# A change to a kernel

A Trainium2 kernel in raw Bass. Each change is traced through the code before it is run; then its result is given, and at the end why.

## The inputs

From the reference program:

~~~python
kernel_name = 'mk_sandwich_d1_jaxref_r4_061a62'
~~~

The reference program's inputs, by name, type and shape:

~~~text
L0_attn_hidden_states: float32 [2, 1024, 512]
L0_attn_w_qkv: float32 [512, 1536]
L0_attn_b_qkv: float32 [1536]
L0_attn_w_proj: float32 [512, 512]
L0_attn_b_proj: float32 [512]
L0_ffn_gate_w: float32 [8, 512]
L0_ffn_w1: float32 [8, 352, 512]
L0_ffn_w2: float32 [8, 512, 352]
L0_ffn_w3: float32 [8, 352, 512]
L0_ffn_sw1: float32 [352, 512]
L0_ffn_sw2: float32 [512, 352]
L0_ffn_sw3: float32 [352, 512]
L0_ffn_expert_bias: float32 [8]
~~~

## The kernel

This version passes the check below. Parts that the changes do not touch are left out, as marked.

~~~python
import math
from contextlib import ExitStack
import numpy as np
import concourse.bass as bass
from concourse import mybir
F32 = mybir.dt.float32
F32R = mybir.dt.float32r
BF16 = mybir.dt.bfloat16
U32 = mybir.dt.uint32
ALU = mybir.AluOpType
ACT = mybir.ActivationFunctionType
P = 128
B, S, D = 2, 1024, 512
HEADS, HD = 16, 32
GROUPS = HEADS // 4
STEPS = B * GROUPS
DC = D // P
CH = 512
HALVES = S // CH
CHUNKS = B * HALVES
TT = CH // P
QT = S // P
HID = 352
MT = 3
MROWS = [128, 128, HID - 256]
E = 8
EPS = 1e-5
MASKED = -1e30
QMID = 256
def slopes():
    start = 2.0 ** (-2.0 ** (-(math.log2(HEADS) - 3)))
    return np.array([start * start ** i for i in range(HEADS)], np.float32)
# ... lines 33 to 48 left out
    def __init__(self, sem, per_turn):
        self.sem, self.per_turn, self.n, self.base = sem, per_turn, 0, 0
    def turn(self, index):
        assert self.n in (0, self.per_turn), self.n
        self.base, self.n = index * self.per_turn, 0
    def start(self, base):
        self.base, self.n = base, 0
    def post(self, ins):
        ins.then_inc(self.sem, 1)
        self.n += 1
    @property
    def count(self):
        return self.base + self.n
    def link(self, eng, ins):
        self.post(ins)
        eng.wait_ge(self.sem, self.count)
SCORE_UNITS = [(pair, qc, j) for pair in range(2) for qc in range(2) for j in range(4 * qc + 4)]
MAX_UNITS = [(h, i) for h in range(4) for k in range(QT // 2) for i in (QT - 1 - k, k)]
NS, NM = len(SCORE_UNITS), len(MAX_UNITS)
MAX_END = 0.79
def spread_maxima():
    work = [min(CH, CH * (qc + 1) - P * j) for _, qc, j in SCORE_UNITS]
    cost = [P * (i + 1) + P for _, i in MAX_UNITS]
    done, at, u = 0, [], 0
    for v in range(NS):
        share = sum(cost) * min(1, sum(work[:v + 1]) / (MAX_END * sum(work)))
        first = u
        while u < NM and done + cost[u] / 2 <= share:
            done, u = done + cost[u], u + 1
        at.append(range(first, u))
    assert u == NM
    return at
def max_bank(u):
    return 2 * (u % 2)
def score_bank(v, e):
    return 3 + (2 * v + e) % 3
MAX_AT = spread_maxima()
PROJ_AT = [5, 7, 8, 10]
ROOTS_AT = [15, 20]
SPLIT_AT = 21
MAX_BY = 1 + max(v for v in range(NS) if MAX_AT[v])
def group_of(v):
    pair, qc, _ = SCORE_UNITS[v]
    return 2 * pair + qc
GROUP_LAST = [max(v for v in range(NS) if group_of(v) == g) for g in range(4)]
GROUP_END = {v: group_of(v) for v in range(NS) if v == NS - 1 or group_of(v + 1) != group_of(v)}
FIRST = [("tr", 0), ("tr", 1), ("gate",), ("logits",)]
LAST_BODY = [("hidden", -1, 0), ("route",), ("hidden", -1, 1), ("scores",), ("hidden", -1, 2),
# ... lines 97 to 103 left out
BODY = list(LAST_BODY)
# ... lines 105 to 113 left out
TENANTS = ("tr", "gate", "logits", "hidden", "scores", "spread", "proj")
class Turns:
    def __init__(self, plan, units_before, k=0):
        self.plan, self.before = plan, units_before
        self.units = [u for u in plan if u[0] in TENANTS]
        assert len(self.units) % 2 == 0
    def slot(self, u):
        return self.units.index(u) % 2
    def bank(self, u):
        return 4 + 2 * self.slot(u)
    def used(self, u):
        return self.before + self.units.index(u) + 1
    def freed(self, u):
        return self.half(self.before) + self.units.index(u) // 2 + 1
    def half(self, n):
        return n // 2 if isinstance(n, int) else self.halved
    def with_half(self, halved):
        self.halved = halved
        return self
def units_in(plan):
    return len([u for u in plan if u[0] in TENANTS])
PRO_UNITS, BODY_UNITS = units_in(FIRST), units_in(BODY)
def first_turns():
    return Turns(FIRST, 0)
def body_turns(c, last):
    turns = Turns(LAST_BODY if last else BODY, PRO_UNITS + c * BODY_UNITS)
    return turns.with_half(PRO_UNITS // 2 + c * (BODY_UNITS // 2))
A_CHAIN = 3
NORM_AT = 3
C_CHAIN_FIRST = 6
C_CHAIN_PROLOGUE = 7
C_CHAIN_ROUTE = 6
C_CHAIN_FINAL = 3
def build(nc, x_in, wqkv, bqk, bv, wp, bp, gate, w1, w3, w2, sw1, sw3, sw2, eb,
          rel, pos, slp_in, ident_in, future_in, iota_in, out):
    ctx = ExitStack()
    with ctx:
        def sem(name):
            return ctx.enter_context(nc.semaphore(name))
        def place(stack, name, shape, dt):
            return stack.enter_context(nc.sbuf_tensor(name, shape, dt))
        qk_d = nc.dram_tensor("qk_split", (STEPS, 2, 2, P, S), F32, kind="Internal").ap()
        v_d = nc.dram_tensor("v_rows", (CHUNKS, CH, D), F32, kind="Internal").ap()
        att_d = nc.dram_tensor("attended", (CHUNKS, GROUPS, P, CH), F32, kind="Internal").ap()
        x1_d = nc.dram_tensor("after_attention", (CHUNKS, P, TT, D), F32, kind="Internal").ap()
        rec_d = nc.dram_tensor("one_over_sums", (STEPS, 4, S), F32, kind="Internal").ap()
        w13r = place(ctx, "w13r", [P, E, 2, DC, HID], BF16)
        w2r = place(ctx, "w2r", [P, E, MT, D], BF16)
        ident = place(ctx, "ident", [P, P], F32)
        identb = place(ctx, "identb", [P, P], BF16)
        future = place(ctx, "future", [P, P], BF16)
        pos_b = place(ctx, "pos_b", [P, 16], F32)
        slp = [place(ctx, f"slp{n}", [P, 4], F32) for n in range(2)]
        with ExitStack() as a:
            wraw = place(a, "wraw", [P, 2, DC, D], F32)
            x_a = place(a, "x_a", [P, TT, D], F32)
            xn_a = place(a, "xn_a", [P, TT, D], F32)
# ... lines 171 to 184 left out
        with ExitStack() as a:
            q_st0 = place(a, "q_st0", [P, 4, S], F32R)
            k_st0 = place(a, "k_st0", [P, 4, S], F32R)
            rel_b = place(a, "rel_b", [P, S], F32)
            v_st0 = place(a, "v_st0", [P, QT, P], F32)
            alibi = place(a, "alibi", [P, 2, S], F32)
            biased = place(a, "biased", [P, 2, S], F32)
            key_bias = [place(a, f"key_bias{n}", [P, 4, 8], F32) for n in range(2)]
            rowmax = place(a, "rowmax", [P, 4, QT], F32)
            shift = place(a, "shift", [P, 4, QT], F32)
            shift_hi = place(a, "shift_hi", [4 * QT, P], F32R)
            shift_lo = place(a, "shift_lo", [4 * QT, P], F32R)
            q_st = [q_st0, place(a, "q_st1", [P, 4, S], F32R)]
            k_st = [k_st0, place(a, "k_st1", [P, 4, S], F32R)]
            v_st = [v_st0, place(a, "v_st1", [P, QT, P], F32)]
            ones = place(a, "ones", [P, HD], F32)
            probs = place(a, "probs", [P, 3, 2, CH], F32)
            raw = place(a, "raw", [P, 2, HALVES, CH], F32)
            sums = place(a, "sums", [P, HD], F32)
            recips = place(a, "recips", [P, HD], F32)
        with ExitStack() as a:
            bp_c = place(a, "bp_c", [P, D], F32)
            x_c = place(a, "x_c", [P, TT, D], F32)
            y_c = place(a, "y_c", [P, TT, D], F32)
            s13_hi = place(a, "s13_hi", [P, 2, DC, HID], F32R)
            s13_lo = place(a, "s13_lo", [P, 2, DC, HID], F32R)
            xs = place(a, "xs", [P, 2, DC, CH], BF16)
            gr = place(a, "gr", [P, 2, MT, CH], BF16)
            st_c = place(a, "st_c", [P, TT, 6], F32)
            mv_c = place(a, "mv_c", [P, TT, 2], F32)
            var_c = place(a, "var_c", [P, TT], F32)
# ... lines 216 to 240 left out
            wp_c = place(a, "wp_c", [P, DC, D], F32)
            att_c = place(a, "att_c", [P, DC, CH], F32)
            rec_c = place(a, "rec_c", [P, 2, CH], F32)
        ps = ctx.enter_context(nc.psum_tensor("ps", [P, 8, 512], F32))
        wraw_third = [wraw[:, 0, :, :], wraw[:, 1, :, :], wraw_v[:, :, :]]
        xs_raw, gr_raw = (t.rearrange(pattern).bitcast(F32)[:, 0:DC * HID]
                          .rearrange("p (d n) -> p d n", d=DC)
# ... lines 248 to 262 left out
        a_xn = sem("a_xn")
# ... lines 264 to 266 left out
        a_mm = sem("a_mm")
        a_hi = sem("a_hi")
        a_ev = sem("a_ev")
        qk_stored = [sem(f"qk_stored{n}") for n in range(4)]
        v_stored = [sem(f"v_stored{n}") for n in range(4)]
        b_tab = sem("b_tab")
        b_init = sem("b_init")
        b_rows_init = sem("b_rows_init")
        b_in = [[sem(f"b_in{n}{pair}") for pair in range(2)] for n in range(2)]
        b_alibi = sem("b_alibi")
        b_kbias = sem("b_kbias")
        b_s1 = sem("b_s1")
        b_max = sem("b_max")
        b_shift = sem("b_shift")
        b_shT = sem("b_shT")
        b_shhi = sem("b_shhi")
        b_shlo = sem("b_shlo")
# ... lines 284 to 327 left out
        def wait_alone(eng, sem, value):
            eng.wait_ge(sem, value)
            eng.sem_inc(waited_alone, 1)
        @block.sync
        def _(sp):
# ... lines 333 to 350 left out
            for third in range(3):
                sp.dma_start(wraw_third[third], wq[:, :, third * D:(third + 1) * D]
                             ).then_inc(wraw_in[third], 16)
            sp.dma_start(pos_b[:, :], pos).then_inc(b_tab, 16)
            sp.dma_start(bqk_a[:, :], bqk).then_inc(biases_in, 16)
            sp.dma_start(bv_a[:, :], bv).then_inc(biases_in, 16)
            v_steps = v_d.rearrange("(b c) (j p) (g d) -> b g p (c j) d", b=B, p=P, d=P)
            def load_pair(it, par, pair):
                if not (isinstance(it, int) and it < 2):
                    sp.wait_ge(b_pv, (it - 2) * NS + (pair + 1) * NS // 2)
                heads = slice(2 * pair, 2 * pair + 2)
                for t, dst, halves in ((0, q_st[par], (0, 1, 0)), (1, k_st[par], (0, 0, 1))):
                    for r, l in enumerate(halves):
                        sp.dma_start(dst[HD * r:HD * (r + 1), heads, :].bitcast(F32),
                                     qk_d[it, t, l, 64 * pair:64 * (pair + 1), :]
                                     .rearrange("(h d) n -> d h n", d=HD)).then_inc(b_in[par][pair], 16)
                cols = slice(64 * pair, 64 * (pair + 1))
                sp.dma_start(v_st[par][:, :, cols], v_steps[it // GROUPS, it % GROUPS, :, :, cols]
                             ).then_inc(b_in[par][pair], 16)
                if pair == 0:
                    sp.dma_start(slp[par][:, :], slp_in[it % GROUPS]).then_inc(b_in[par][0], 16)
            def store_rows(it, par):
                if isinstance(it, int) and it == 0:
                    sp.wait_ge(b_rows_init, 1)
                sp.wait_ge(b_shhi, it + 1)
                sp.dma_start(q_st[par][96:97, :, :].bitcast(F32).rearrange("p h (i n) -> p (h i) n", n=P),
                             shift_hi[:, :].bitcast(F32)).then_inc(b_rows, 16)
                sp.wait_ge(b_shlo, it + 1)
                sp.dma_start(q_st[par][97:98, :, :].bitcast(F32).rearrange("p h (i n) -> p (h i) n", n=P),
                             shift_lo[:, :].bitcast(F32)).then_inc(b_rows, 16)
            def store_pair(it, pair):
                sp.wait_ge(b_raw, 4 * it + 2 * pair + 2)
                if pair == 0 and not (isinstance(it, int) and it == 0):
                    sp.wait_ge(b_rec, it)
                for e in range(2):
                    row = 64 * pair + HD * e
                    sp.dma_start(sums[row:row + HD, :],
                                 raw[64 + HD * e:65 + HD * e, pair, :, :]
                                 .rearrange("p c (m n) -> p (c m) n", n=HD)).then_inc(sums_moved, 16)
                sp.dma_start(att_by_step(it)[64 * pair:64 * (pair + 1)], raw[0:64, pair, :, :]
                             ).then_inc(att_stored[pair], 16)
            def store_recips(it):
                sp.wait_ge(b_rec, it + 1)
                sp.dma_start(rec_d[it].rearrange("h (m n) -> (h m) n", n=HD), recips[:, :]
                             ).then_inc(sums_moved, 16)
            def att_by_step(it):
                return att_d.rearrange("(b c) g p n -> b g p c n", c=HALVES)[it // GROUPS, it % GROUPS]
            def sp_step(it, par, more=True, maxima=True, scores=True, invert=True):
                if more:
                    if isinstance(it, int) and it == 0:
                        sp.wait_ge(a_mm, 12 * CHUNKS)
                    load_pair(it + 1, 1 - par, 0)
                if scores:
                    store_pair(it - 1, 0)
                if maxima:
# ... lines 406 to 414 left out
            sp.wait_ge(w_lo_done, 3)
            sp.wait_ge(a_xn, CHUNKS)
            sp.wait_ge(a_tr, CHUNKS * DC)
            for s in range(4):
# ... lines 419 to 435 left out
            def load_rec(c, r):
                for h in range(4):
                    sp.dma_start(rec_c[HD * h:HD * (h + 1), :, :],
                                 rec_chunks[c // HALVES, c % HALVES, 2 * r:2 * r + 2, h, :]
                                 .partition_broadcast(HD)
                                 ).then_inc(c_rec, 16)
            def load_att(c):
                sp.dma_start(att_c[:, :, :], att_d[c].rearrange("g p n -> p g n")).then_inc(c_att, 16)
# ... lines 444 to 493 left out
        def _(pool):
# ... lines 495 to 500 left out
                               ).then_inc(routed_in, 16)
                pool.dma_start(w2r[:, e, :, :], w2[e].rearrange("m p n -> p m n")
                               ).then_inc(routed_in, 16)
            pool.wait_ge(a_mm, 12 * CHUNKS)
            pool.memset(ones[:, :], 1.0).then_inc(b_init, 1)
            pool.wait_ge(b_tab, 32)
            def alibi_table(it, par, h):
                if not (isinstance(it, int) and it == 0 and h < 2):
                    wait_alone(pool, b_max, (it * 4 + h - 1) * QT)
                pool.tensor_scalar(alibi[:, h % 2, :], rel_b[:, :], slp[par][:, h:h + 1], None,
                                   ALU.mult).then_inc(b_alibi, 1)
            def tables(it, par, n):
                pool.wait_ge(b_in[par][0], 8 * 16 * (n + 1))
                for h in range(2):
                    alibi_table(it, par, h)
                if not (isinstance(it, int) and it < 2):
                    wait_alone(pool, b_exp, 2 * NS * (it - 1))
                for h in range(4):
                    last = pool.tensor_scalar(key_bias[par][:, h, :], pos_b[:, 0:8],
                                              slp[par][:, h:h + 1], None, ALU.mult)
                last.then_inc(b_kbias, 1)
                for h in range(2, 4):
                    alibi_table(it, par, h)
            tables(0, 0, 0)
            pool.wait_ge(b_alibi, 4)
            for n in range(2):
                pool.memset(q_st[n][96:128, :, :].bitcast(F32), 0.0)
                last = pool.memset(k_st[n][96:128, :, :].bitcast(F32), 1.0)
# ... lines 529 to 534 left out
            def normalise_heads(c):
                for g in range(GROUPS):
                    if g == 0:
                        wait_alone(pool, c_att, 16 * (c + 1))
                    if g % 2 == 0:
                        wait_alone(pool, c_rec, 16 * 4 * (2 * c + g // 2 + 1))
                    pool.tensor_tensor(att_c[:, g, :], att_c[:, g, :], rec_c[:, g % 2, :], ALU.mult
                                       ).then_inc(c_mul, 1)
# ... lines 543 to 545 left out
            def low_halves(c):
                for m in range(MT):
                    r = MROWS[m]
                    wait_alone(pool, c_ghi, c * MT + m + 1)
                    pool.tensor_tensor(g_lo[0:r, m, :], g_c[0:r, m, :], g_hi[0:r, m, :],
                                       ALU.subtract).then_inc(c_glo, 1)
# ... lines 552 to 569 left out
        def _(act):
            def split_w(third):
                act.wait_ge(wraw_in[third], 16)
                act.copy(wqkv_hi[:, :, third * D:(third + 1) * D], wraw_third[third]
                         ).then_inc(w_hi_done, 1)
            def root_a(c):
                act.wait_ge(a_var, c + 1)
                act.activation(std_a[:, :], var_a[:, :], ACT.Sqrt).then_inc(a_std, 1)
            def high_a(c):
                for d in range(DC):
                    act.wait_ge(a_tr, c * DC + d + 1)
                    if d == 0 and not (isinstance(c, int) and c == 0):
                        act.wait_ge(a_mm, c * 12)
                    act.copy(xT_hi_a[:, d, :], ps[:, d, :]).then_inc(a_xhi, 1)
# ... lines 584 to 620 left out
            def shift_rows(it):
                act.wait_ge(b_shT, it + 1)
                if not (isinstance(it, int) and it == 0):
                    act.wait_ge(b_rows, 32 * it)
                act.copy(shift_hi[:, :], ps[0:4 * QT, 0, 0:P]).then_inc(b_shhi, 1)
            def root(n):
                act.wait_ge(c_var, n)
                act.activation(std_c[:, :], var_c[:, :], ACT.Sqrt).then_inc(c_std, 1)
            def split_high(k):
                act.wait_ge(c_sraw[k], 16)
                act.copy(s13_hi[:, k, :, :], (xs_raw, gr_raw)[k]).then_inc(c_shi, 1)
            def copy_out(it, g):
                act.wait_ge(b_pv, it * NS + GROUP_LAST[g] + 1)
                if g % 2 == 0 and not (isinstance(it, int) and it == 0):
                    act.wait_ge(att_stored[g // 2], 16 * it)
                    if g == 0:
                        act.wait_ge(sums_moved, 16 * (5 * it - 1))
                act.copy(raw[:, g // 2, g % 2, :], ps[:, 6 + g % 2, :]).then_inc(b_raw, 1)
            def act_step(it, par, maxima=True, scores=True):
                for v in range(NS):
                    for n, at in enumerate(ROOTS_AT):
                        if not maxima and v == at:
                            root(n + 1)
                    if not maxima and v in (SPLIT_AT, SPLIT_AT + 1):
                        split_high(v - SPLIT_AT)
                    if scores:
                        exps(it - 1, 1 - par, v)
                        if v - 2 in GROUP_END:
                            copy_out(it - 1, GROUP_END[v - 2])
                    if v == MAX_BY + 1 and maxima:
                        shift_rows(it)
                if scores:
                    copy_out(it - 1, 3)
            act_step(0, 0, scores=False)
            for s in range(4):
                act.wait_ge(qk_stored[s], 16 * 2 * CHUNKS)
                act.wait_ge(v_stored[s], 16 * CHUNKS)
# ... lines 658 to 661 left out
            act_step(STEPS, 0, maxima=False)
            act.wait_ge(b_pv, STEPS * NS)
            act.copy(sel_c[0:HD, :], ident[0:HD, 0:E]).then_inc(c_sel, 1)
            act.copy(sel_c[HD:HD + E, :], ident[HD:HD + E, HD:HD + E]).then_inc(c_sel, 1)
            def act_units(w, c, nxt, roots):
                for u in w.plan:
# ... lines 668 to 716 left out
        def _(dve):
            ca = Chain(a_chain, A_CHAIN)
            cc = Chain(c_chain, None)
            def norm_a(c):
                ca.turn(c)
                wait_alone(dve, ax_in, 16 * (c + 1))
                for t in range(TT):
                    last = dve.bn_stats(st_a[:, t, :], x_a[:, t, :])
                ca.post(last)
                wait_alone(dve, a_chain, ca.count)
                for t in range(TT):
                    last = dve.bn_aggr(mv_a[:, t, :], st_a[:, t, :])
                ca.link(dve, last)
                dve.tensor_scalar(var_a[:, :], mv_a[:, :, 1], EPS, None, ALU.add).then_inc(a_var, 1)
                dve.wait_ge(a_std, c + 1)
                ca.link(dve, dve.reciprocal(rstd_a[:, :], std_a[:, :]))
                for t in range(TT):
                    last = dve.tensor_scalar(xn_a[:, t, :], x_a[:, t, :], mv_a[:, t, 0:1],
                                             rstd_a[:, t:t + 1], ALU.subtract, ALU.mult)
                last.then_inc(a_xn, 1)
            def low_a(c):
                for d in range(DC):
                    dve.wait_ge(a_xhi, c * DC + d + 1)
                    dve.tensor_tensor(xT_lo_a[:, d, :], ps[:, d, :], xT_hi_a[:, d, :],
                                      ALU.subtract).then_inc(a_xlo, 1)
            def split_w(third):
                dve.wait_ge(w_hi_done, third + 1)
                dve.tensor_tensor(wqkv_lo[:, :, third * D:(third + 1) * D], wraw_third[third],
                                  wqkv_hi[:, :, third * D:(third + 1) * D], ALU.subtract
                                  ).then_inc(w_lo_done, 1)
            def dve_a(c, last):
                for g in range(12):
                    slot = g % 4
                    if g < 8:
                        dve.wait_ge(a_hi, c * 8 + g + 1)
                        dve.scalar_tensor_tensor(
                            out=qk_out[:, slot, 1, :], in0=ps[:, 4 + slot, :],
                            scalar=bqk_a[:, g:g + 1], in1=qk_out[:, slot, 0, :],
                            op0=ALU.add, op1=ALU.subtract).then_inc(a_ev, 1)
                    else:
                        dve.wait_ge(a_mm, c * 12 + g + 1)
                        dve.tensor_tensor(v_out[:, slot, :], ps[:, 4 + slot, :], bv_a[:, :],
                                          ALU.add).then_inc(a_ev, 1)
                    if g == NORM_AT and not last:
                        norm_a(c + 1)
                if not last:
                    low_a(c + 1)
                    for slot in range(4):
                        dve.wait_ge(v_stored[slot], 16 * (c + 1))
# ... lines 766 to 770 left out
            with dve.Fori(0, CHUNKS - 1) as c:
                dve_a(c, False)
            dve_a(CHUNKS - 1, True)
            dve.wait_ge(b_tab, 32)
            def row_max(it, u):
                h, i = MAX_UNITS[u]
                width = P * (i + 1)
                if u % QT == 0:
                    dve.wait_ge(b_alibi, it * 4 + h + 1)
                if u == 0 and not (isinstance(it, int) and it == 0):
                    dve.wait_ge(b_shift, it)
                if not (isinstance(it, int) and it == 0 and u < 2):
                    dve.wait_ge(b_max, it * NM + u - 1)
                wait_alone(dve, b_s1, it * NM + u + 1)
                dve.tensor_tensor_reduce(
                    biased[:, u % 2, 0:width],
                    ps[:, max_bank(u):max_bank(u) + 2, :].rearrange("p a b -> p (a b)")[:, 0:width],
                    alibi[:, h % 2, S - width:S], 1.0, -3e38, ALU.add, ALU.max,
                    rowmax[:, h, i:i + 1]).then_inc(b_max, 1)
            def shifts(it, par):
                dve.wait_ge(b_max, it * NM + NM)
                if not (isinstance(it, int) and it == 0):
                    dve.wait_ge(b_shT, it)
                for h in range(4):
                    last = dve.scalar_tensor_tensor(
                        out=shift[:, h, :], in0=pos_b[:, 8:16], scalar=slp[par][:, h:h + 1],
                        in1=rowmax[:, h, :], op0=ALU.mult, op1=ALU.subtract)
                last.then_inc(b_shift, 1)
            def shift_low(it):
                dve.wait_ge(b_shhi, it + 1)
                dve.tensor_tensor(shift_lo[:, :], ps[0:4 * QT, 0, 0:P], shift_hi[:, :], ALU.subtract
                                  ).then_inc(b_shlo, 1)
            def invert_sums(it):
                dve.wait_ge(sums_moved, 16 * (5 * it + 4))
                dve.reciprocal(recips[:, :], sums[:, :]).then_inc(b_rec, 1)
            def dve_step(it, par, maxima=True):
                for v in range(NS):
                    if v == 4 and not (isinstance(it, int) and it < 2):
                        invert_sums(it - 2)
                    if maxima:
                        for u in MAX_AT[v]:
                            row_max(it, u)
                        if v == MAX_BY:
                            shifts(it, par)
                        if v == MAX_BY + 1:
                            shift_low(it)
            dve_step(0, 0)
            dve_step(1, 1)
            with dve.Fori(1, STEPS // 2) as n:
                dve_step(2 * n, 0)
                dve_step(2 * n + 1, 1)
            def split_low(k):
                dve.wait_ge(c_shi, k + 1)
                if k < 2:
                    dve.tensor_tensor(s13_lo[:, k, :, :], (xs_raw, gr_raw)[k], s13_hi[:, k, :, :],
                                      ALU.subtract).then_inc(c_slo, 1)
                else:
                    dve.tensor_tensor(s2_lo[:, :, :], g_c[:, :, :], s2_hi[:, :, :], ALU.subtract
                                      ).then_inc(c_slo, 1)
            def gathered(n):
                wait_alone(dve, c_chain, cc.count)
                for t in range(TT):
                    last = dve.bn_aggr(mv_c[:, t, :], st_c[:, t, :])
                cc.link(dve, last)
                dve.tensor_scalar(var_c[:, :], mv_c[:, :, 1], EPS, None, ALU.add).then_inc(c_var, 1)
            def inverted(n):
                dve.wait_ge(c_std, n)
                cc.link(dve, dve.reciprocal(rstd_c[:, :], std_c[:, :]))
            def normed(t, dst, src):
                return dve.tensor_scalar(dst, src, mv_c[:, t, 0:1], rstd_c[:, t:t + 1],
                                         ALU.subtract, ALU.mult)
# ... lines 842 to 967 left out
            def final(c, roots):
                dve.wait_ge(c_down, (c + 1) * (E + 1))
                for t in range(TT):
                    last = dve.bn_stats(st_c[:, t, :], ps[:, t, :])
                cc.post(last)
                gathered(TT)
                inverted(roots + 1)
                for t in range(TT):
                    last = normed(t, y_c[:, t, :], ps[:, t, :])
                last.then_inc(c_y, 1)
# ... lines 978 to 998 left out
        def _(pe):
            def split_product(dst, terms, start=True, stop=True):
                for n, (lhsT, rhs) in enumerate(terms):
                    last = pe.matmul(dst, lhsT, rhs, start=start and n == 0,
                                     stop=stop and n == len(terms) - 1)
                return last
            def transposes_a(c):
                pe.wait_ge(a_xn, c + 1)
                for d in range(DC):
                    for t in range(TT):
                        last = pe.transpose(ps[:, d, t * P:(t + 1) * P],
                                            xn_a[:, t, d * P:(d + 1) * P], ident[:, :])
                    last.then_inc(a_tr, 1)
            def pe_a(c, first, last):
                for g in range(12):
                    if g == 8 and not last:
                        transposes_a(c + 1)
                    if g % 4 == 0 and first:
                        pe.wait_ge(w_lo_done, g // 4 + 1)
                    if not (isinstance(c, int) and c == 0 and g < 4):
                        pe.wait_ge(a_ev, c * 12 + g - 3)
                    for d in range(DC):
                        if g == 0:
                            pe.wait_ge(a_xlo, c * DC + d + 1)
                        if g < 8:
                            hi, lo = (w[:, d, g * P:(g + 1) * P] for w in (wqkv_hi, wqkv_lo))
                            terms = [(hi, xT_hi_a[:, d, :]), (hi, xT_lo_a[:, d, :]),
                                     (lo, xT_hi_a[:, d, :])]
                        else:
                            t = g - 8
                            hi, lo = (w[:, d, t * P:(t + 1) * P] for w in (xT_hi_a, xT_lo_a))
                            terms = [(hi, wqkv_hi[:, d, 2 * D:]), (hi, wqkv_lo[:, d, 2 * D:]),
                                     (lo, wqkv_hi[:, d, 2 * D:])]
                        product = split_product(ps[:, 4 + g % 4, :], terms, start=d == 0,
                                                stop=d == DC - 1)
                    product.then_inc(a_mm, 1)
            pe.wait_ge(ident_loaded, 16)
            transposes_a(0)
            pe_a(0, True, False)
            with pe.Fori(1, CHUNKS - 1) as c:
                pe_a(c, False, False)
            pe_a(CHUNKS - 1, False, True)
            pe.wait_ge(a_ev, 12 * CHUNKS)
            pe.wait_ge(consts_b, 1)
            pe.wait_ge(mask_in, 16)
            def max_scores(it, u, par):
                h, i = MAX_UNITS[u]
                width = P * (i + 1)
                if u == 0 and not (isinstance(it, int) and it == 0):
                    pe.wait_ge(b_shlo, it)
                if not (u < 2 and isinstance(it, int) and it == 0):
                    pe.wait_ge(b_max, it * NM + (u - 1))
                for c in range(0, width, 512):
                    w = min(512, width - c)
                    last = pe.matmul(ps[:, max_bank(u) + c // 512, 0:w],
                                     q_st[par][0:96, h, i * P:(i + 1) * P],
                                     k_st[par][0:96, h, c:c + w], start=True, stop=True)
                last.then_inc(b_s1, 1)
            def scores_of(it, v, par):
                pair, qc, j = SCORE_UNITS[v]
                q0 = max(P * j, CH * qc)
                width = CH * (qc + 1) - q0
                for e in range(2):
                    h = 2 * pair + e
                    if not (2 * v + e < 3 and isinstance(it, int) and it == 0):
                        pe.wait_ge(b_exp, (it * NS + v) * 2 + e - 2)
                    last = pe.matmul(ps[:, score_bank(v, e), 0:width], k_st[par][:, h, j * P:(j + 1) * P],
                                     q_st[par][:, h, q0:q0 + width], start=True, stop=P * j != q0)
                    if P * j == q0:
                        last = pe.matmul(ps[:, score_bank(v, e), 0:P], identb[:, :], future[:, :],
                                         start=False, stop=True)
                    last.then_inc(b_st, 1)
            def values_of(it, v, par):
                pair, qc, j = SCORE_UNITS[v]
                g = group_of(v)
                q0 = max(P * j, CH * qc)
                width = CH * (qc + 1) - q0
                if j == 0 and not (g < 2 and isinstance(it, int) and it == 0):
                    pe.wait_ge(b_raw, it * 4 + (g - 1))
                for e in range(2):
                    pe.wait_ge(b_exp, (it * NS + v) * 2 + e + 1)
                    h = 2 * pair + e
                    for row, lhsT in ((HD * e, v_st[par][:, j, HD * h:HD * (h + 1)]),
                                      (64 + HD * e, ones[:, :])):
                        last = pe.matmul(ps[row:row + HD, 6 + g % 2, q0 - CH * qc:CH], lhsT,
                                         probs[:, v % 3, e, 0:width], start=j == 0,
                                         stop=j == 4 * qc + 3, tile_position=(0, row))
                last.then_inc(b_pv, 1)
            def project_first(t):
                if t == 0:
                    pe.wait_ge(c_wp, 32)
                    pe.wait_ge(c_mul, GROUPS)
                    pe.wait_ge(b_max, STEPS * NM)
                    pe.wait_ge(b_shlo, STEPS)
                if t == 3:
                    pe.wait_ge(p_out, 1)
# ... lines 1095 to 1098 left out
                if t == TT - 1:
                    pe.wait_ge(p_proj, TT)
                    pe.sem_inc(c_proj, 1)
            def pe_step(it, par, n, maxima=True, scores=True):
                if scores:
                    if isinstance(it, int) and it == 1:
                        pe.wait_ge(b_init, 1)
                    pe.wait_ge(b_rows, 32 * it)
                for v in range(NS):
                    if not maxima and v in PROJ_AT:
                        project_first(PROJ_AT.index(v))
                    if scores:
                        scores_of(it - 1, v, 1 - par)
                    if maxima:
                        for u in MAX_AT[v]:
                            if u == 0:
                                pe.wait_ge(b_in[par][0], 8 * 16 * (n + 1))
                            if u == NM // 2:
                                pe.wait_ge(b_in[par][1], 7 * 16 * (n + 1))
                            max_scores(it, u, par)
                    if scores and v:
                        values_of(it - 1, v - 1, 1 - par)
                    if maxima and v == MAX_BY + 1:
                        pe.wait_ge(b_shift, it + 1)
                        pe.transpose(ps[0:4 * QT, 0, 0:P],
                                     shift[:, :, :].rearrange("p h i -> p (h i)"), ident[:, :]
                                     ).then_inc(b_shT, 1)
                if scores:
                    values_of(it - 1, NS - 1, 1 - par)
            pe_step(0, 0, 0, scores=False)
            pe_step(1, 1, 0)
            with pe.Fori(1, STEPS // 2) as n:
                pe_step(2 * n, 0, n)
                pe_step(2 * n + 1, 1, n)
            pe_step(STEPS, 0, None, maxima=False)
            pe.wait_ge(b_raw, 4 * STEPS)
            def down(w, c, e):
                if e < 0:
                    pe.wait_ge(x_free, c + 1)
                    pe.wait_ge(c_slo, 3)
                for m in range(MT):
                    r = MROWS[m]
                    if e < 0:
                        pe.wait_ge(c_glo, c * MT + m + 1)
                    else:
                        u = ("hidden", e, m)
                        pe.wait_ge(c_free[w.slot(u)], w.freed(u))
                    for t in range(TT):
                        tok = slice(t * P, (t + 1) * P)
                        if e < 0:
                            last = split_product(
                                ps[:, t, :],
                                [(g_hi[0:r, m, tok], s2_hi[0:r, m, :]),
                                 (g_hi[0:r, m, tok], s2_lo[0:r, m, :]),
                                 (g_lo[0:r, m, tok], s2_hi[0:r, m, :])], start=m == 0, stop=False)
                        else:
                            last = pe.matmul(ps[:, t, :], gr[0:r, e % 2, m, tok], w2r[0:r, e, m, :],
                                             start=False, stop=e == E - 1 and m == MT - 1)
                last.then_inc(c_down, 1)
# ... lines 1158 to 1234 left out
def kernel(**inputs):
# ... lines 1236 to 1239 left out
    def columns(w):
        return np.ascontiguousarray(np.swapaxes(w, -1, -2))
    def rows_padded(w):
        w = columns(w)
        w = np.pad(w, [(0, 0)] * (w.ndim - 2) + [(0, pad), (0, 0)])
        return w.reshape(*w.shape[:-2], MT, P, D)
# ... lines 1246 to 1265 left out
    args = [nc.dram_tensor(f"in_{k}", v.shape, mybir.dt.from_np(v.dtype), kind="ExternalInput").ap()
            for k, v in arrays.items()]
    args.append(nc.dram_tensor("y", (B, S, D), F32, kind="ExternalOutput").ap())
# ... lines 1269 to 1272 left out
~~~

## The check

Each version is built for the chip and then run in the instruction-level simulator with its race detector on. The run must end, and the outputs must be finite and agree with the reference within bounds. A version can fail by a data race, a semaphore race, a deadlock, NaN or inf, wrong values, a read of memory that it has not written, or a refusal by the build. The simulator fills memory that was never written with NaN and refuses most reads of bytes that still belong to an earlier tile.

## Change 1, to the kernel above

~~~diff
--- before.py
+++ after.py
@@ -78,6 +78,8 @@
         at.append(range(first, u))
     assert u == NM
     return at
+MAX_IN_A = [range(NM * max(0, g - 1) // 10, NM * g // 10) if g else range(0) for g in range(11)]
+MAX_IN_A.append(range(0))
 def max_bank(u):
     return 2 * (u % 2)
 def score_bank(v, e):
@@ -164,6 +166,9 @@
         future = place(ctx, "future", [P, P], BF16)
         pos_b = place(ctx, "pos_b", [P, 16], F32)
         slp = [place(ctx, f"slp{n}", [P, 4], F32) for n in range(2)]
+        key_bias = [place(ctx, f"key_bias{n}", [P, 4, 8], F32) for n in range(2)]
+        rowmax = place(ctx, "rowmax", [P, 4, QT], F32)
+        shift = place(ctx, "shift", [P, 4, QT], F32)
         with ExitStack() as a:
             wraw = place(a, "wraw", [P, 2, DC, D], F32)
             x_a = place(a, "x_a", [P, TT, D], F32)
@@ -187,11 +192,6 @@
             k_st0 = place(a, "k_st0", [P, 4, S], F32R)
             rel_b = place(a, "rel_b", [P, S], F32)
             v_st0 = place(a, "v_st0", [P, QT, P], F32)
-            alibi = place(a, "alibi", [P, 2, S], F32)
-            biased = place(a, "biased", [P, 2, S], F32)
-            key_bias = [place(a, f"key_bias{n}", [P, 4, 8], F32) for n in range(2)]
-            rowmax = place(a, "rowmax", [P, 4, QT], F32)
-            shift = place(a, "shift", [P, 4, QT], F32)
             shift_hi = place(a, "shift_hi", [4 * QT, P], F32R)
             shift_lo = place(a, "shift_lo", [4 * QT, P], F32R)
             q_st = [q_st0, place(a, "q_st1", [P, 4, S], F32R)]
@@ -202,14 +202,14 @@
             raw = place(a, "raw", [P, 2, HALVES, CH], F32)
             sums = place(a, "sums", [P, HD], F32)
             recips = place(a, "recips", [P, HD], F32)
+            place(a, "for_stage_c", [P, 6784], F32)
+            alibi = place(a, "alibi", [P, 2, S], F32)
         with ExitStack() as a:
             bp_c = place(a, "bp_c", [P, D], F32)
             x_c = place(a, "x_c", [P, TT, D], F32)
             y_c = place(a, "y_c", [P, TT, D], F32)
             s13_hi = place(a, "s13_hi", [P, 2, DC, HID], F32R)
             s13_lo = place(a, "s13_lo", [P, 2, DC, HID], F32R)
-            xs = place(a, "xs", [P, 2, DC, CH], BF16)
-            gr = place(a, "gr", [P, 2, MT, CH], BF16)
             st_c = place(a, "st_c", [P, TT, 6], F32)
             mv_c = place(a, "mv_c", [P, TT, 2], F32)
             var_c = place(a, "var_c", [P, TT], F32)
@@ -241,6 +241,8 @@
             wp_c = place(a, "wp_c", [P, DC, D], F32)
             att_c = place(a, "att_c", [P, DC, CH], F32)
             rec_c = place(a, "rec_c", [P, 2, CH], F32)
+            xs = place(a, "xs", [P, 2, DC, CH], BF16)
+            gr = place(a, "gr", [P, 2, MT, CH], BF16)
         ps = ctx.enter_context(nc.psum_tensor("ps", [P, 8, 512], F32))
         wraw_third = [wraw[:, 0, :, :], wraw[:, 1, :, :], wraw_v[:, :, :]]
         xs_raw, gr_raw = (t.rearrange(pattern).bitcast(F32)[:, 0:DC * HID]
@@ -501,8 +503,6 @@
                                ).then_inc(routed_in, 16)
                 pool.dma_start(w2r[:, e, :, :], w2[e].rearrange("m p n -> p m n")
                                ).then_inc(routed_in, 16)
-            pool.wait_ge(a_mm, 12 * CHUNKS)
-            pool.memset(ones[:, :], 1.0).then_inc(b_init, 1)
             pool.wait_ge(b_tab, 32)
             def alibi_table(it, par, h):
                 if not (isinstance(it, int) and it == 0 and h < 2):
@@ -522,6 +522,9 @@
                 for h in range(2, 4):
                     alibi_table(it, par, h)
             tables(0, 0, 0)
+            pool.wait_ge(a_mm, 12 * CHUNKS)
+            pool.memset(ones[:, :], 1.0).then_inc(b_init, 1)
+            pool.wait_ge(b_init, 1)
             pool.wait_ge(b_alibi, 4)
             for n in range(2):
                 pool.memset(q_st[n][96:128, :, :].bitcast(F32), 0.0)
@@ -651,7 +654,7 @@
                         shift_rows(it)
                 if scores:
                     copy_out(it - 1, 3)
-            act_step(0, 0, scores=False)
+            shift_rows(0)
             for s in range(4):
                 act.wait_ge(qk_stored[s], 16 * 2 * CHUNKS)
                 act.wait_ge(v_stored[s], 16 * CHUNKS)
@@ -744,6 +747,32 @@
                 dve.tensor_tensor(wqkv_lo[:, :, third * D:(third + 1) * D], wraw_third[third],
                                   wqkv_hi[:, :, third * D:(third + 1) * D], ALU.subtract
                                   ).then_inc(w_lo_done, 1)
+            def row_max(it, u):
+                h, i = MAX_UNITS[u]
+                width = P * (i + 1)
+                if u % QT == 0:
+                    dve.wait_ge(b_alibi, it * 4 + h + 1)
+                if u == 0 and not (isinstance(it, int) and it == 0):
+                    dve.wait_ge(b_shift, it)
+                wait_alone(dve, b_s1, it * NM + u + 1)
+                scores = ps[:, max_bank(u):max_bank(u) + 2, :].rearrange("p a b -> p (a b)")[:, 0:width]
+                dve.tensor_tensor_reduce(
+                    scores, scores,
+                    alibi[:, h % 2, S - width:S], 1.0, -3e38, ALU.add, ALU.max,
+                    rowmax[:, h, i:i + 1]).then_inc(b_max, 1)
+            def shifts(it, par):
+                dve.wait_ge(b_max, it * NM + NM)
+                if not (isinstance(it, int) and it == 0):
+                    dve.wait_ge(b_shT, it)
+                for h in range(4):
+                    last = dve.scalar_tensor_tensor(
+                        out=shift[:, h, :], in0=pos_b[:, 8:16], scalar=slp[par][:, h:h + 1],
+                        in1=rowmax[:, h, :], op0=ALU.mult, op1=ALU.subtract)
+                last.then_inc(b_shift, 1)
+            def shift_low(it):
+                dve.wait_ge(b_shhi, it + 1)
+                dve.tensor_tensor(shift_lo[:, :], ps[0:4 * QT, 0, 0:P], shift_hi[:, :], ALU.subtract
+                                  ).then_inc(b_shlo, 1)
             def dve_a(c, last):
                 for g in range(12):
                     slot = g % 4
@@ -759,6 +788,11 @@
                                           ALU.add).then_inc(a_ev, 1)
                     if g == NORM_AT and not last:
                         norm_a(c + 1)
+                    if last:
+                        if g == 1:
+                            dve.wait_ge(b_tab, 32)
+                        for u in MAX_IN_A[g]:
+                            row_max(0, u)
                 if not last:
                     low_a(c + 1)
                     for slot in range(4):
@@ -771,35 +805,6 @@
             with dve.Fori(0, CHUNKS - 1) as c:
                 dve_a(c, False)
             dve_a(CHUNKS - 1, True)
-            dve.wait_ge(b_tab, 32)
-            def row_max(it, u):
-                h, i = MAX_UNITS[u]
-                width = P * (i + 1)
-                if u % QT == 0:
-                    dve.wait_ge(b_alibi, it * 4 + h + 1)
-                if u == 0 and not (isinstance(it, int) and it == 0):
-                    dve.wait_ge(b_shift, it)
-                if not (isinstance(it, int) and it == 0 and u < 2):
-                    dve.wait_ge(b_max, it * NM + u - 1)
-                wait_alone(dve, b_s1, it * NM + u + 1)
-                dve.tensor_tensor_reduce(
-                    biased[:, u % 2, 0:width],
-                    ps[:, max_bank(u):max_bank(u) + 2, :].rearrange("p a b -> p (a b)")[:, 0:width],
-                    alibi[:, h % 2, S - width:S], 1.0, -3e38, ALU.add, ALU.max,
-                    rowmax[:, h, i:i + 1]).then_inc(b_max, 1)
-            def shifts(it, par):
-                dve.wait_ge(b_max, it * NM + NM)
-                if not (isinstance(it, int) and it == 0):
-                    dve.wait_ge(b_shT, it)
-                for h in range(4):
-                    last = dve.scalar_tensor_tensor(
-                        out=shift[:, h, :], in0=pos_b[:, 8:16], scalar=slp[par][:, h:h + 1],
-                        in1=rowmax[:, h, :], op0=ALU.mult, op1=ALU.subtract)
-                last.then_inc(b_shift, 1)
-            def shift_low(it):
-                dve.wait_ge(b_shhi, it + 1)
-                dve.tensor_tensor(shift_lo[:, :], ps[0:4 * QT, 0, 0:P], shift_hi[:, :], ALU.subtract
-                                  ).then_inc(b_shlo, 1)
             def invert_sums(it):
                 dve.wait_ge(sums_moved, 16 * (5 * it + 4))
                 dve.reciprocal(recips[:, :], sums[:, :]).then_inc(b_rec, 1)
@@ -814,7 +819,8 @@
                             shifts(it, par)
                         if v == MAX_BY + 1:
                             shift_low(it)
-            dve_step(0, 0)
+            shifts(0, 0)
+            shift_low(0)
             dve_step(1, 1)
             with dve.Fori(1, STEPS // 2) as n:
                 dve_step(2 * n, 0)
@@ -1002,6 +1008,19 @@
                     last = pe.matmul(dst, lhsT, rhs, start=start and n == 0,
                                      stop=stop and n == len(terms) - 1)
                 return last
+            def max_scores(it, u, par):
+                h, i = MAX_UNITS[u]
+                width = P * (i + 1)
+                if u == 0 and not (isinstance(it, int) and it == 0):
+                    pe.wait_ge(b_shlo, it)
+                if not (u < 2 and isinstance(it, int) and it == 0):
+                    pe.wait_ge(b_max, it * NM + (u - 1))
+                for c in range(0, width, 512):
+                    w = min(512, width - c)
+                    last = pe.matmul(ps[:, max_bank(u) + c // 512, 0:w],
+                                     q_st[par][0:96, h, i * P:(i + 1) * P],
+                                     k_st[par][0:96, h, c:c + w], start=True, stop=True)
+                last.then_inc(b_s1, 1)
             def transposes_a(c):
                 pe.wait_ge(a_xn, c + 1)
                 for d in range(DC):
@@ -1032,6 +1051,13 @@
                         product = split_product(ps[:, 4 + g % 4, :], terms, start=d == 0,
                                                 stop=d == DC - 1)
                     product.then_inc(a_mm, 1)
+                    if last:
+                        for u in MAX_IN_A[g]:
+                            if u == 0:
+                                pe.wait_ge(b_in[0][0], 8 * 16)
+                            if u == NM // 2:
+                                pe.wait_ge(b_in[0][1], 7 * 16)
+                            max_scores(0, u, 0)
             pe.wait_ge(ident_loaded, 16)
             transposes_a(0)
             pe_a(0, True, False)
@@ -1041,19 +1067,6 @@
             pe.wait_ge(a_ev, 12 * CHUNKS)
             pe.wait_ge(consts_b, 1)
             pe.wait_ge(mask_in, 16)
-            def max_scores(it, u, par):
-                h, i = MAX_UNITS[u]
-                width = P * (i + 1)
-                if u == 0 and not (isinstance(it, int) and it == 0):
-                    pe.wait_ge(b_shlo, it)
-                if not (u < 2 and isinstance(it, int) and it == 0):
-                    pe.wait_ge(b_max, it * NM + (u - 1))
-                for c in range(0, width, 512):
-                    w = min(512, width - c)
-                    last = pe.matmul(ps[:, max_bank(u) + c // 512, 0:w],
-                                     q_st[par][0:96, h, i * P:(i + 1) * P],
-                                     k_st[par][0:96, h, c:c + w], start=True, stop=True)
-                last.then_inc(b_s1, 1)
             def scores_of(it, v, par):
                 pair, qc, j = SCORE_UNITS[v]
                 q0 = max(P * j, CH * qc)
@@ -1099,6 +1112,10 @@
                 if t == TT - 1:
                     pe.wait_ge(p_proj, TT)
                     pe.sem_inc(c_proj, 1)
+            def transpose_shifts(it):
+                pe.wait_ge(b_shift, it + 1)
+                pe.transpose(ps[0:4 * QT, 0, 0:P], shift[:, :, :].rearrange("p h i -> p (h i)"),
+                             ident[:, :]).then_inc(b_shT, 1)
             def pe_step(it, par, n, maxima=True, scores=True):
                 if scores:
                     if isinstance(it, int) and it == 1:
@@ -1119,13 +1136,10 @@
                     if scores and v:
                         values_of(it - 1, v - 1, 1 - par)
                     if maxima and v == MAX_BY + 1:
-                        pe.wait_ge(b_shift, it + 1)
-                        pe.transpose(ps[0:4 * QT, 0, 0:P],
-                                     shift[:, :, :].rearrange("p h i -> p (h i)"), ident[:, :]
-                                     ).then_inc(b_shT, 1)
+                        transpose_shifts(it)
                 if scores:
                     values_of(it - 1, NS - 1, 1 - par)
-            pe_step(0, 0, 0, scores=False)
+            transpose_shifts(0)
             pe_step(1, 1, 0)
             with pe.Fori(1, STEPS // 2) as n:
                 pe_step(2 * n, 0, n)
~~~

### Trace

1. The diff, hunk by hunk.
   - `MAX_IN_A` spreads NM=32 maxima units over g = 0..11.
   - `key_bias`, `rowmax` and `shift` become persistent. `biased` is dropped. `alibi` goes behind `place(a, "for_stage_c", [P, 6784], F32)`.
   - `xs` and `gr` go to the end of stage C's layout.
   - Pool: the `a_mm` wait and the `ones` memset move after `tables(0, 0, 0)`, and a `b_init` wait is added.
   - ACT: `act_step(0, 0, scores=False)` becomes `shift_rows(0)`.
   - DVE: `row_max` moves up, writes in place in PSUM banks 0-3, and loses its `b_max` wait. It runs in `dve_a(last)`. `dve_step(0, 0)` becomes `shifts(0, 0)` and `shift_low(0)`.
   - PE: `max_scores` runs in `pe_a(last)`, and `pe_step(0, ...)` becomes `transpose_shifts(0)`.

2. Unit coverage. NM = 4 * 8 = 32. g=0 gives `range(0)`, g=1 gives 0..2, g=2 gives 3..5, g=6 gives 16..18, g=10 gives 28..31, g=11 none. All 32 appear once, in order. PE and DVE use the same table, so the counts of `b_s1` and `b_max` reach 32 as before. Closed.

3. PSUM banks. Do the maxima in banks 0-3 meet stage A's transposes there? In the last chunk `if g == 8 and not last` keeps `transposes_a` out. Banks 0-3 still hold chunk 3's transposed x, read by ACT's `high_a` and DVE's `low_a`. PE at g=0 waits `a_xlo` at c*DC+d+1 for each d, so all four reads are done before u=0, which comes after g=1. Projections use banks 4-7. No overlap.

4. `row_max` in place. The operands are `scores` as in0 and out (F32, PSUM) and `alibi` in SBUF. There is one PSUM tensor input and 4-byte writes, which the Trainium skill's PSUM page allows. Does the removed `dve.wait_ge(b_max, it * NM + u - 1)` matter? It protected `biased[:, u % 2]`, which is gone. In PSUM, unit u+2 reuses the bank pair. PE waits `b_max` at it*NM+(u+2)-1 = u+1, which means unit u has finished, and DVE then waits `b_s1` for u+2. So every write of a bank pair has a semaphore on both sides. `rowmax` of step 1 waits `b_shift`. Closed.

5. Deadlock, first trip. PE after g=1: u=0 waits `b_in[0][0]` at 128, and u=2 waits `b_max` >= 1. DVE after its own g=1 waits `b_tab` 32 and `b_alibi` 1, then reduces u=0. Pool's alibi tables 0 and 1 wait `b_tab` and `b_in[0][0]`, not `b_max`. Middle: u=16 at g=6 needs `b_alibi` 3. Pool's table h=2 waits `b_max` (2-1)*8 = 8, reached at u=7 in g=3. h=3 waits 16, reached at u=15, and u=24 comes later. Last: u=31 at g=10 needs `b_max` 30. The key_bias wait is skipped for it<2. PE's next group waits `a_ev` c*12+g-3, for groups DVE has already passed. No cycle among these.

6. Do the loads behind `b_in[0]` depend on chunk 3's own stores? SP waits `w_lo_done` 3, `a_xn` CHUNKS and `a_tr` CHUNKS*DC, all reached by chunk 2's tail. The body of `for s in range(4):` is left out. Step 0 is batch 0, which needs chunks 0 and 1 only, and waiting on `a_tr` would be idle if full stores were awaited. Nothing printed makes a cycle.

7. Early writes into stage A memory. What does step 0 write while chunk 3 still runs? It writes q_st0, k_st0, rel_b and v_st0 (16384+16384+4096+4096 = 40960 bytes), plus `alibi`, `key_bias`, `rowmax` and `shift`. The last three are now persistent and overlap nothing. The loads of the first group keep their old gate.

8. Where is `alibi`? Before it in stage B: 40960, shift_hi/lo 1024, q_st1/k_st1/v_st1 36864, ones 128, probs 12288, raw 8192, sums/recips 256, pad 27136. Sum 126848; alibi spans 126848..135040. Stage A by the shapes in use: wraw 16384, x_a and xn_a 16384, wraw_v 8192, xT hi/lo 16384, wqkv hi/lo 49152, qk_out 16384, v_out 8192, bv_a 2048, about 200 of small ones: near 133300. So the table could meet stage A's last 6.4 KiB. What lies there is in the left-out lines 171-184. If it is wraw_v (starting near 125100 as last buffer), it is dead after `w_lo_done` 3 and the write is safe. If v_out or bv_a, it would be a race. Undecided on the page.

9. Pool after the tables. The memset of `ones` and those of q_st/k_st rows 96:128 now follow `a_mm` 48. Previously `b_alibi` 4 also implied PE's `a_ev` wait; now `b_max` 16 comes at g=5, so it does not. q_st1, k_st1 and ones now span 41984..78976. The earlier version wrote alibi at 40960 and ones near 95700 with only `a_mm`, so bytes there are ones PE alone still reads at that point. Rows 96:128 of q_st0 are outside `max_scores`' `[0:96]`. `pool.wait_ge(b_init, 1)` needs the memset's own increment and is met.

10. Shift tail. DVE: `shifts(0, 0)` waits `b_max` 32, then posts `b_shift`. PE, after `a_ev` 48, runs `transpose_shifts(0)` on `b_shift` 1 into bank 0, whose last maxima reader is covered by that count. ACT's `shift_rows(0)` waits `b_shT` 1, DVE's `shift_low(0)` waits `b_shhi` 1. shift_hi overlays stage A at 40960, written only after PE passed `a_ev` 48. Step 1's u=0 waits `b_shlo` 1. Counts match the loop.

11. `xs`/`gr` at the end of C. They hold raw weights during the last step. Their offset is not computable, but the pad's name and alibi's position put alibi, dead by then, in that area. xs plus gr is 14336 bytes, and C's total does not change.

12. Weighing. Counts, banks and the wait graph close. The riskiest new access is Pool's early `alibi` write at 126848. Every other early-written buffer was deliberately taken out of stage A's way, but the line that would settle this one is not printed; the nearest is SP's `w_lo_done` 3 wait. Forecast: a pass, with a race through that overlap as the main alternative.

Verdict before the run: it passes the check (chance of passing: 60 in 100).

### Result

The version failed with a data race.

~~~text
RaceCondition: Single-core race (core 0)
WRITE(alibi) without proper synchronization with prior op READ(bqk_a) which is DVE instruction #112, but this WRITE is only synchronized with DVE instructions through #107.
Prior Instruction I-2568 : DVE TensorScalarPtr wait:S[a_hi]>=25 out=[dt.float32r@qk_out_set+512:[[4096, 128], [1, 512]]] in=[dt.float32@ps_set+2048:[[4096, 128], [1, 512]], dt.float32@bqk_a_set:[[8, 128], [1, 1]], dt.float32r@qk_out_set:[[4096, 128], [1, 512]]] op0=AluOpType.add reverse0=False op1=AluOpType.subtract reverse1=False apply_transpose=False is_tensor_scalar_addr=False is_scalar_tensor_tensor=True is_tensor_tensor_scan=False negate_second_output=False  update:S[a_ev]++1
Current Instruction I-745 :  PL TensorScalarPtr out=[dt.float32@alibi_set+1024:[[2048, 128], [1, 1024]]] in=[dt.float32@rel_b_set:[[1024, 128], [1, 1024]], dt.float32@slp0_set+1:[[4, 128], [1, 1]]] op0=AluOpType.mult reverse0=False op1=AluOpType.bypass reverse1=False apply_transpose=False is_tensor_scalar_addr=False is_scalar_tensor_tensor=False is_tensor_tensor_scan=False negate_second_output=False  update:S[b_alibi]++1
~~~

## Trying a fix

Step 8 found this overlap and left it open. The message settles it: Pool's write at `alibi_set+1024`, the second table, at bytes 130944 to 135040 of the stage, meets `bqk_a`, which DVE reads on `a_hi` 25, group 0 of chunk 3. Both tables must start behind all of stage A.

~~~diff
--- before.py
+++ after.py
@@ -203,5 +203,5 @@
             sums = place(a, "sums", [P, HD], F32)
             recips = place(a, "recips", [P, HD], F32)
-            place(a, "for_stage_c", [P, 6784], F32)
+            place(a, "for_stage_c", [P, 8416], F32)
             alibi = place(a, "alibi", [P, 2, S], F32)
         with ExitStack() as a:
~~~

Stage A likely ends at 133328 bytes, or 133376 with small tensors rounded to 32. The pad of 33664 bytes starts `alibi` at 99712 + 33664 = 133376, clear of `bqk_a`, `bv_a` and `v_out`. It ends at 141568. With 71264 bytes of persistent tensors that is 212832, just below 212992. The main risk is space or coarser rounding; a later fault in the overlays of stage C could also show. A pass is more likely. Chance of passing: 72 in 100.

The patched version was refused by the build.

~~~text
AssertionError: ran out of SBUF while allocating tensor alibi (dt.float32[128, 2, 1024]); need 8192B, have 8160B (base=221184, top=229344)
  line 1283, in kernel: build(nc, *args)
  line 206, in build: alibi = place(a, "alibi", [P, 2, S], F32)
  line 156, in place: return stack.enter_context(nc.sbuf_tensor(name, shape, dt))
~~~

### A second try, on top of the first

The first patch fell short on space: the build refused it before a run could test whether the race is gone. `alibi` starts at 221184 and the top is 229344, so 8160 bytes are left for its 8192, and 32 are missing. The sum in the first forecast left out 160 bytes of small allocations and rounding. The start at 133376 behind the persistent tensors should stay, since stage A likely ends there. A persistent tensor must give way instead. `shift` need not be persistent: DVE writes it in `shifts(0, 0)`, after its wait for `a_mm` 48 at group 11, when PE has read all of its operands. Its 128 bytes go back into stage B at 40960, in front of `shift_hi`, which ACT already writes there soon after. With 128 bytes more before it the pad shrinks by 32 floats to 8384, so `alibi` keeps its offset and starts at 221056.

~~~diff
--- before.py
+++ after.py
@@ -169,5 +169,4 @@
         key_bias = [place(ctx, f"key_bias{n}", [P, 4, 8], F32) for n in range(2)]
         rowmax = place(ctx, "rowmax", [P, 4, QT], F32)
-        shift = place(ctx, "shift", [P, 4, QT], F32)
         with ExitStack() as a:
             wraw = place(a, "wraw", [P, 2, DC, D], F32)
@@ -193,4 +192,5 @@
             rel_b = place(a, "rel_b", [P, S], F32)
             v_st0 = place(a, "v_st0", [P, QT, P], F32)
+            shift = place(a, "shift", [P, 4, QT], F32)
             shift_hi = place(a, "shift_hi", [4 * QT, P], F32R)
             shift_lo = place(a, "shift_lo", [4 * QT, P], F32R)
@@ -203,5 +203,5 @@
             sums = place(a, "sums", [P, HD], F32)
             recips = place(a, "recips", [P, HD], F32)
-            place(a, "for_stage_c", [P, 8416], F32)
+            place(a, "for_stage_c", [P, 8384], F32)
             alibi = place(a, "alibi", [P, 2, S], F32)
         with ExitStack() as a:
~~~

`alibi` now ends at 221056 + 8192 = 229248, 96 bytes below the top, and still starts 133376 bytes into the stage, likely behind all of stage A. `shift` likely falls on matmul operands whose reads `a_mm` 48 covers. The buffers from `shift_hi` to `recips` move up by 128 bytes, which could meet an early load of stage C through a left-out line. The race itself has not been retested, yet a pass is more likely than not. Chance of passing: 77 in 100.

The patched version passed the check.

The pass fits both moves. It proves neither that `alibi` now clears all of stage A nor that `shift` lies on finished operands: both rest on a guess at left-out lines, and the patched version was not run on a chip. The patch cures the fault and keeps the early maxima. It costs 6400 bytes more of pad than change 1 and the persistence of `shift`. The first try's "must start behind all of stage A" is stricter than the rule: bytes of stage A that nothing reads or writes any more would also do. The 160 bytes left out of the sum do not explain the refusal alone, since 212832 plus 160 is 212992 exactly. The other 32 are the gap between 224 KiB, which is 229376, and the message's top of 229344.

## Why change 1 failed

Change 1 starts `tables(0, 0, 0)` before Pool's wait on `a_mm` and lays `alibi` over `bqk_a`. While the bytes overlap, the Pool write must be ordered after the last read beneath it, as the message asks. In the passing kernel `pool.wait_ge(a_mm, 12 * CHUNKS)` gave that order for `bqk_a`: at 48, PE had passed its `a_ev` wait for 36+11-3 = 44, so all eight DVE reads of `bqk_a` in the last chunk were finished.

A chip would be harmed too (not run). Unit 8, in group 3, waits `b_alibi` 2, so the h=1 table lands before DVE reads the biases of groups 4 to 7, likely overwritten.

The trace in hindsight. Step 8's hope was "If it is wraw_v (starting near 125100 as last buffer), it is dead". The trace's own numbers speak against it. Step 7 gives the early-loaded buffers 40960 bytes, and step 8's wraw, x_a, xn_a and wraw_v are 16384+16384+8192 = 40960. SP's printed gates (`w_lo_done`, `a_xn`, `a_tr`) retire these four. So wraw_v likely sits at the front, and the tail from 126848 holds other buffers. The race candidates, "v_out or bv_a", left out `bqk_a`, one of the "small ones".

Step 12 called the `w_lo_done` wait the nearest closing line, though it says nothing of `bqk_a`. Its claim that every other early-written buffer was taken out of stage A's way is false: `q_st0`, `k_st0`, `rel_b` and `v_st0` were not moved and lie over stage A's front, safe only where those bytes are dead. Step 5 sampled u=16 and u=24 but not u=8 in group 3, which forces the overwrite before groups 4 to 7. Step 7 lists `shift` among the buffers written while chunk 3 still runs, but `shifts(0, 0)` comes after `dve_a(CHUNKS - 1, True)`, whose last group waits for `a_mm` 48. Step 9's remark that PE alone still reads the bytes written after `a_mm` was not shown; the patched version relies on a like guess for `shift`.

To carry over. When a write is moved ahead of a phase-ending wait, place its bytes over the earlier phase's layout and check each buffer still read or written there, small bias tables included. The gates of loads already allowed early help to show which bytes are dead.
